# A change to a kernel

A Trainium2 kernel in raw Bass. Each change is traced through the code before it is run; then its result is given, and at the end why.

## The inputs

From the reference program:

~~~python
kernel_name = 'mk_dlrm_tower_d1_rec_r8_2ba5e7'
~~~

The reference program's inputs, by name, type and shape:

~~~text
dense_ctx: float32 [512, 16]
ids: int32 [512, 39]
tbl_0: float32 [1000, 16]
tbl_1: float32 [125000, 16]
tbl_2: float32 [1000, 16]
tbl_3: float32 [125000, 16]
tbl_4: float32 [12500, 16]
tbl_5: float32 [1000, 16]
tbl_6: float32 [125000, 16]
tbl_7: float32 [12500, 16]
tbl_8: float32 [1250, 16]
tbl_9: float32 [12500, 16]
tbl_10: float32 [125000, 16]
tbl_11: float32 [125000, 16]
tbl_12: float32 [12500, 16]
tbl_13: float32 [125000, 16]
tbl_14: float32 [1000, 16]
tbl_15: float32 [12500, 16]
tbl_16: float32 [1250, 16]
tbl_17: float32 [12500, 16]
tbl_18: float32 [1250, 16]
tbl_19: float32 [125000, 16]
tbl_20: float32 [1250, 16]
tbl_21: float32 [125000, 16]
tbl_22: float32 [125000, 16]
tbl_23: float32 [12500, 16]
tbl_24: float32 [125000, 16]
tbl_25: float32 [1250, 16]
tbl_26: float32 [1000, 16]
tbl_27: float32 [12500, 16]
tbl_28: float32 [125000, 16]
tbl_29: float32 [1250, 16]
tbl_30: float32 [125000, 16]
tbl_31: float32 [12500, 16]
tbl_32: float32 [1250, 16]
tbl_33: float32 [1250, 16]
tbl_34: float32 [1250, 16]
tbl_35: float32 [1000, 16]
tbl_36: float32 [1000, 16]
tbl_37: float32 [1000, 16]
tbl_38: float32 [125000, 16]
W_top1: float32 [272, 512]
b_top1: float32 [512]
W_top2: float32 [512, 256]
b_top2: float32 [256]
W_top3: float32 [256, 1]
L0_rec_W0: float32 [1, 1521, 128]
L0_rec_W1: float32 [1, 4992, 128]
~~~

## The kernel

This version passes the check below.

~~~python
from contextlib import ExitStack
import numpy as np
import concourse.bass as bass
from concourse import mybir
ALU = mybir.AluOpType
ACT = mybir.ActivationFunctionType
F32 = mybir.dt.float32
F32R = mybir.dt.float32r
BF16 = mybir.dt.bfloat16
I32 = mybir.dt.int32
P = 128
FIELDS = 39
DIM = 16
BATCH = 512
HALF = 20
UNIT = 64
UNITS = BATCH // UNIT
BLOCK = 32
BLOCKS = BATCH // BLOCK
GROUP = 128
GROUPS = BATCH // GROUP
COLS = BLOCK * DIM
SUB = P // DIM
SUBS = BLOCK // SUB
WIDE = FIELDS + 1
TILES = 6
LEFT = FIELDS * (FIELDS + 1) // 2 - TILES * P
QUAD = 32
H1, H2 = 512, 256
def first_of_pair():
    return [p % FIELDS for p in range(P)]
def pair_tiles():
    first = first_of_pair()
    room = {i: TILES * first.count(i) for i in range(FIELDS)}
    partners = {i: [i] if i >= LEFT else [] for i in range(FIELDS)}
    need = {i: room[i] - len(partners[i]) for i in range(FIELDS)}
    open_fields = list(range(FIELDS))
    while open_fields:
        open_fields.sort(key=lambda i: (need[i], i))
        v = open_fields.pop(0)
        wins = need[v]
        for n, w in enumerate(open_fields):
            if n < wins:
                partners[v].append(w)
            else:
                partners[w].append(v)
                need[w] -= 1
        assert 0 <= wins <= len(open_fields)
    assert all(len(partners[i]) == room[i] for i in range(FIELDS))
    tiles = []
    for _ in range(TILES):
        tiles.append([partners[i].pop() for i in first])
    return tiles
def part_row(field, part):
    return 64 * (field // HALF) + part * HALF + field % HALF
def selections():
    sel = np.zeros((P, TILES + 2, P), np.float32)
    back = np.zeros((P, WIDE), np.float32)
    tiles = [first_of_pair(), *pair_tiles()]
    for n, fields in enumerate(tiles):
        for p, i in enumerate(fields):
            for part in range(3):
                sel[part_row(i, part), n, p] = 1
    for i in range(LEFT):
        for quadrant in range(4):
            for part in range(3):
                sel[part_row(i, part), TILES + 1, QUAD * quadrant + i] = 1
    for i in range(FIELDS):
        for part in range(3):
            back[part_row(i, part), i] = 1
    return sel, back
def pair_rows():
    first, none = first_of_pair(), FIELDS * FIELDS
    ij = np.full((TILES + 1, P), none)
    ji = np.full((TILES + 1, P), none)
    for t, second in enumerate(pair_tiles()):
        for p, (i, j) in enumerate(zip(first, second)):
            ij[t, p] = i * FIELDS + j
            if i != j:
                ji[t, p] = j * FIELDS + i
    for quadrant in range(4):
        for i in range(LEFT):
            ij[TILES, QUAD * quadrant + i] = i * FIELDS + i
    return ij, ji
def build(nc, table, ids, offsets, w0_ij, w0_ji, w1, sel, back, ident, dense, wt1, bt1, wt2, bt2, wt3, out):
    ctx = ExitStack()
    with ctx:
        def sb(name, shape, dt=F32):
            return ctx.enter_context(nc.sbuf_tensor(name, shape, dt))
        def bank(name, shape=(P, COLS), dt=F32):
            return ctx.enter_context(nc.psum_tensor(name, list(shape), dt))
        def sem(name):
            return ctx.enter_context(nc.semaphore(name))
        NPROD, NPART = 4, 6
        ids_sb = sb("ids_sb", [P, UNITS, HALF], I32)
        off_sb = sb("off_sb", [P, HALF], I32)
        rows = sb("rows", [P, UNITS, HALF], I32)
        gathered = sb("gathered", [P, 2, HALF, DIM])
        rest = sb("rest", [P, HALF, DIM])
        parts = sb("parts", [P, 2, DIM, 64], BF16)
        turned = sb("turned", [P, 2, UNIT * DIM], BF16)
        sel_f = sb("sel_f", [P, TILES + 2, P])
        sel_sb = sb("sel_sb", [P, TILES + 2, P], BF16)
        back_f = sb("back_f", [P, WIDE])
        back_sb = sb("back_sb", [P, WIDE], BF16)
        ident_f = sb("ident_f", [P, P])
        ident_b = sb("ident_b", [P, P], BF16)
        w0a = sb("w0a", [P, TILES + 1, P])
        w0b = sb("w0b", [P, TILES + 1, P])
        w0_hi = sb("w0_hi", [P, TILES + 1, P], F32R)
        w0_lo = sb("w0_lo", [P, TILES, P], F32R)
        first = sb("first", [P, 2, COLS])
        prod = sb("prod", [P, NPROD, COLS])
        prod_hi = sb("prod_hi", [P, NPART, COLS], F32R)
        prod_lo = sb("prod_lo", [P, NPART, COLS], F32R)
        square = sb("square", [P, 2, COLS])
        square_parts = sb("square_parts", [P, 2, COLS], F32R)
        x1 = sb("x1", [P, COLS])
        turned_hi = sb("turned_hi", [P, 2, SUBS, P], F32R)
        turned_lo = sb("turned_lo", [P, 2, SUBS, P], F32R)
        columns = sb("columns", [P, 2, UNIT // SUB, 2, WIDE], F32R)
        diag = sb("diag", [P, 2, SUBS, 2, SUB * WIDE], F32R)
        dots = sb("dots", [P, 2, WIDE, GROUP])
        w1_sb = sb("w1_sb", [P, FIELDS, P])
        dense_sb = sb("dense_sb", [P, GROUPS, DIM])
        dense_t = sb("dense_t", [DIM, BATCH])
        wt1_sb = sb("wt1_sb", [P, 2, H1])
        wtd_sb = sb("wtd_sb", [DIM, H1])
        wt2_sb = sb("wt2_sb", [P, H1 // P, H2])
        wt3_sb = sb("wt3_sb", [P, H2 // P])
        bt1_sb = sb("bt1_sb", [P, H1 // P])
        bt2_sb = sb("bt2_sb", [P, H2 // P])
        z2 = sb("z2", [P, GROUP])
        h1 = sb("h1", [P, H1 // P, GROUP])
        h2 = sb("h2", [P, H2 // P, GROUP])
        y = sb("y", [1, BATCH])
        copies = [bank(f"copies{i}") for i in range(3)]
        sums = [bank(f"sums{i}") for i in range(2)]
        ring = [bank(f"ring{i}") for i in range(2)]
        tower = bank("tower")
        ids_in = sem("ids_in")
        w0_in = sem("w0_in")
        sel_in = sem("sel_in")
        w1_in = sem("w1_in")
        ring_low = sem("ring_low")
        tower_in = sem("tower_in")
        ready = sem("ready")
        zeroed = sem("zeroed")
        rows_ready = sem("rows_ready")
        unit_in = [sem(f"unit_in{i}") for i in range(2)]
        rest_step = sem("rest_step")
        parts_ready = sem("parts_ready")
        ring_full = sem("ring_full")
        ring_drained = sem("ring_drained")
        copied = sem("copied")
        first_ready = sem("first_ready")
        prod_ready = sem("prod_ready")
        hi_ready = sem("hi_ready")
        lo_ready = sem("lo_ready")
        squared = sem("squared")
        square_hi = sem("square_hi")
        square_ready = sem("square_ready")
        tile_used = sem("tile_used")
        square_used = sem("square_used")
        sums_stored = sem("sums_stored")
        diag_in = [sem(f"diag_in{i}") for i in range(2)]
        tower_full = sem("tower_full")
        tower_drained = sem("tower_drained")
        stored = sem("stored")
        steps = [0, 1, 2, 3, "S", 4, 5]
        copy_order = [("first", 0), ("second", 0, 0), ("second", 0, 1), ("second", 0, 2)]
        copies_before = {}
        for k in range(BLOCKS):
            for step, new in ((0, [("second", k, 3)]),
                              (1, [("squares", k), ("second", k, 4)]),
                              (2, [("first", k + 1), ("second", k, 5)]),
                              (3, [("second", k + 1, 0)]),
                              (4, [("second", k + 1, 1)]),
                              (5, [("second", k + 1, 2)])):
                copies_before[k, step] = [x for x in new if x[1] < BLOCKS]
                copy_order += copies_before[k, step]
        copy_no = {what: n for n, what in enumerate(copy_order)}
        ring_order = [("dense", 0), ("field", 0, 0), ("field", 0, 1), ("columns", 0)]
        ring_after = {}
        for k in range(BLOCKS + 1):
            for step, new in ((0, [("field", k // 2 + 1, 0), ("field", k // 2 + 1, 1)]),
                              (1, [("x1", k - 1)]),
                              (3, [("dot", k - 1, 0)]),
                              ("S", [("dot", k - 1, 1)]),
                              (4, [("dot", k - 1, 2), ("columns", k // 2 + 1)]),
                              (5, [("dot", k - 1, 3)])):
                ring_after[k, step] = [x for x in new if (k > 0 if x[0] in ("x1", "dot") else k % 2 and k < BLOCKS - 1)]
                ring_order += ring_after[k, step]
        ring_no = {what: n for n, what in enumerate(ring_order)}
        low_no = {what: n for n, what in enumerate(x for x in ring_order if x[0] in ("columns", "x1"))}
        NMLP = 4
        tower_fills, tower_stores = {}, {}
        for g in range(GROUPS - 1):
            k = 4 * (g + 1)
            for n, (dk, step) in enumerate(((2, 4), (3, 1), (3, 4), (4, 1))):
                tower_fills[k + dk, step] = (g, n)
            for n, (dk, step) in enumerate(((3, 0), (3, 2), (3, 5), (4, 2))):
                tower_stores[k + dk, step] = (g, n)
        def by_sub(of):
            return of[:, 0:UNIT // SUB * WIDE].rearrange("p (s i) -> p s i", i=WIDE)
        block = ctx.enter_context(nc.Block())
        @block.sync
        def _(sp):
            for f, n in ((0, HALF), (1, FIELDS - HALF)):
                sp.dma_start(ids_sb[64 * f:64 * f + 64, :, 0:n],
                             ids.rearrange("(u b) i -> b u i", b=UNIT)[:, :, HALF * f:HALF * f + n]).then_inc(ids_in, 16)
            sp.dma_start(off_sb[:], offsets).then_inc(ids_in, 16)
            sp.dma_start(sel_f[:], sel).then_inc(sel_in, 16)
            sp.dma_start(back_f[:], back).then_inc(sel_in, 16)
            sp.dma_start(ident_f[:], ident).then_inc(sel_in, 16)
            sp.dma_start(w0a[:], w0_ij).then_inc(w0_in, 16)
            sp.dma_start(w0b[:], w0_ji).then_inc(w0_in, 16)
            sp.dma_start(dense_sb[:], dense.rearrange("(g b) d -> b g d", b=GROUP)).then_inc(tower_in, 16)
            sp.dma_start(wt1_sb[:], wt1[0:2 * P, :].rearrange("(k p) n -> p k n", p=P)).then_inc(tower_in, 16)
            sp.dma_start(wtd_sb[:], wt1[2 * P:2 * P + DIM, :]).then_inc(tower_in, 16)
            sp.dma_start(wt2_sb[:], wt2.rearrange("(k p) n -> p k n", p=P)).then_inc(tower_in, 16)
            sp.dma_start(wt3_sb[:], wt3).then_inc(tower_in, 16)
            sp.dma_start(bt1_sb[:], bt1).then_inc(tower_in, 16)
            sp.dma_start(bt2_sb[:], bt2).then_inc(tower_in, 16)
            sp.dma_start(w1_sb[:], w1.rearrange("(i j) h -> j i h", i=FIELDS)).then_inc(w1_in, 16)
            sp.wait_ge(zeroed, 4)
            for k in range(BLOCKS):
                u, s0 = k // 2, SUBS * (k % 2)
                sp.wait_ge(ring_low, low_no["columns", u] + 1)
                if k >= 2:
                    sp.wait_ge(ring_full, ring_no["dot", k - 2, SUBS - 1] + 1)
                for b in range(SUB):
                    sp.dma_start(diag[DIM * b:DIM * b + DIM, k % 2, :, :, WIDE * b:WIDE * b + WIDE].bitcast(F32),
                                 columns[DIM * b:DIM * b + DIM, u % 2, s0:s0 + SUBS, :, :].bitcast(F32))\
                        .then_inc(diag_in[k % 2], 16)
            sp.wait_ge(tower_drained, NMLP * GROUPS)
            sp.dma_start(out.rearrange("b o -> o b"), y[:]).then_inc(stored, 16)
            sp.wait_ge(stored, 16)
        @block.gpsimd
        def _(pool):
            pool.memset(gathered[64:P, :, HALF - 1, :], 0.0).then_inc(zeroed, 1)
            pool.wait_ge(zeroed, 1)
            pool.memset(columns[:, :, :, 0, FIELDS:WIDE].bitcast(F32), 1.0).then_inc(zeroed, 1)
            pool.wait_ge(zeroed, 2)
            pool.memset(columns[:, :, :, 1, FIELDS:WIDE].bitcast(F32), 0.0).then_inc(zeroed, 1)
            pool.wait_ge(zeroed, 3)
            pool.memset(diag[:].bitcast(F32), 0.0).then_inc(zeroed, 1)
            pool.wait_ge(rows_ready, 2)
            for u in range(UNITS):
                if u >= 2:
                    pool.wait_ge(parts_ready, u - 1)
                for q in range(HALF):
                    n = P if HALF + q < FIELDS else UNIT
                    pool.indirect_dma_start(
                        gathered[0:n, u % 2, q, :], None, table,
                        bass.IndirectOffsetOnAxis(ap=rows[0:n, u, q:q + 1], axis=0)).then_inc(unit_in[u % 2], 16)
        @block.vector
        def _(dve):
            nc.vector.memset(ids_sb[64:P, :, HALF - 1:HALF], 0).then_inc(rows_ready, 1)
            dve.wait_ge(rows_ready, 1)
            dve.wait_ge(ids_in, 48)
            nc.vector.tensor_tensor(rows[:], ids_sb[:], off_sb[:].unsqueeze(1).broadcast_to([P, UNITS, HALF]),
                                    ALU.add).then_inc(rows_ready, 1)
            nc.vector.memset(parts[:, :, :, 3 * HALF:64], 0.0).then_inc(ready, 1)
            dve.wait_ge(sel_in, 48)
            nc.vector.tensor_copy(sel_sb[:], sel_f[:]).then_inc(ready, 1)
            nc.vector.tensor_copy(back_sb[:], back_f[:]).then_inc(ready, 1)
            nc.vector.tensor_copy(ident_b[:], ident_f[:]).then_inc(ready, 1)
            dve.wait_ge(w0_in, 32)
            nc.vector.tensor_tensor(w0a[:], w0a[:], w0b[:], ALU.add).then_inc(ready, 1)
            dve.wait_ge(ready, 5)
            nc.vector.tensor_copy(w0_hi[:], w0a[:]).then_inc(ready, 1)
            dve.wait_ge(ready, 6)
            nc.vector.tensor_tensor(w0_lo[:], w0a[:, 0:TILES, :], w0_hi[:, 0:TILES, :], ALU.subtract).then_inc(ready, 1)
            for quadrant in (1, 3):
                q0 = QUAD * quadrant
                nc.vector.tensor_tensor(w0_hi[q0:q0 + QUAD, TILES, :], w0a[q0:q0 + QUAD, TILES, :],
                                        w0_hi[q0:q0 + QUAD, TILES, :], ALU.subtract).then_inc(ready, 1)
            def split(u, step):
                g = gathered[:, u % 2, :, :].rearrange("p q d -> p d q")
                r = rest[:].rearrange("p q d -> p d q")
                high, middle, low = (parts[:, u % 2, :, HALF * n:HALF * n + HALF] for n in range(3))
                if step == 0:
                    dve.wait_ge(unit_in[u % 2], 16 * HALF * (u // 2 + 1))
                    if u == 0:
                        dve.wait_ge(zeroed, 1)
                    if u >= 2:
                        dve.wait_ge(ring_full, ring_no["field", u - 2, 1] + 1)
                    nc.vector.tensor_copy(high, g).then_inc(rest_step, 1)
                if step == 1:
                    dve.wait_ge(rest_step, 3 * u + 1)
                    nc.vector.tensor_tensor(r, g, high, ALU.subtract).then_inc(rest_step, 1)
                if step == 2:
                    dve.wait_ge(rest_step, 3 * u + 2)
                    nc.vector.tensor_copy(middle, r).then_inc(rest_step, 1)
                if step == 3:
                    dve.wait_ge(rest_step, 3 * u + 3)
                    nc.vector.tensor_tensor(low, r, middle, ALU.subtract).then_inc(parts_ready, 1)
            def product(m):
                k, t = divmod(m, TILES)
                n = copy_no["second", k, t]
                dve.wait_ge(first_ready, k + 1)
                dve.wait_ge(copied, n + 1)
                if m >= NPROD:
                    dve.wait_ge(lo_ready, m - NPROD + 1)
                nc.vector.tensor_tensor(prod[:, m % NPROD, :], first[:, k % 2, :], copies[n % 3][:], ALU.mult)\
                    .then_inc(prod_ready, 1)
            def low(m):
                dve.wait_ge(hi_ready, m + 1)
                if m >= NPART:
                    dve.wait_ge(tile_used, m - NPART + 1)
                nc.vector.tensor_tensor(prod_lo[:, m % NPART, :], prod[:, m % NPROD, :],
                                        prod_hi[:, m % NPART, :], ALU.subtract).then_inc(lo_ready, 1)
            def square_low(k):
                dve.wait_ge(square_hi, k + 1)
                half = square_parts[64:P, k % 2, :]
                nc.vector.tensor_tensor(half, square[64:P, k % 2, :], half, ALU.subtract).then_inc(square_ready, 1)
            def columns_low(u):
                n = ring_no["columns", u]
                dve.wait_ge(ring_drained, n + 1)
                if u >= 2:
                    dve.wait_ge(diag_in[1], 16 * SUB * (u - 1))
                nc.vector.tensor_tensor(columns[:, u % 2, :, 1, 0:FIELDS], by_sub(ring[n % 2])[:, :, 0:FIELDS],
                                        columns[:, u % 2, :, 0, 0:FIELDS], ALU.subtract).then_inc(ring_low, 1)
            def turned_low(k):
                n = ring_no["x1", k]
                dve.wait_ge(ring_drained, n + 1)
                if k >= 2:
                    dve.wait_ge(ring_full, ring_no["dot", k - 2, SUBS - 1] + 1)
                nc.vector.tensor_tensor(turned_lo[:, k % 2, :, :], ring[n % 2][:].rearrange("p (s h) -> p s h", h=P),
                                        turned_hi[:, k % 2, :, :], ALU.subtract).then_inc(ring_low, 1)
            def after(k, step):
                for what in ring_after.get((k, step), []):
                    if what[0] == "columns":
                        columns_low(what[1])
                    if what[0] == "x1":
                        turned_low(what[1])
            for step in range(4):
                split(0, step)
            columns_low(0)
            before = None
            product(0)
            product(1)
            for k in range(BLOCKS):
                for step in steps:
                    if step == "S":
                        square_low(k)
                    else:
                        m = TILES * k + step
                        if m + 2 < TILES * BLOCKS:
                            product(m + 2)
                        low(m)
                        if k % 2 == 0 and k < BLOCKS - 2 and step >= 4:
                            split(k // 2 + 1, 2 * (step - 4))
                            split(k // 2 + 1, 2 * (step - 4) + 1)
                    if before:
                        after(*before)
                    before = (k, step)
            after(*before)
            for step in steps:
                after(BLOCKS, step)
        @block.scalar
        def _(act):
            def store_field(u, half):
                n = ring_no["field", u, half]
                act.wait_ge(ring_full, n + 1)
                p0 = 64 * half
                if u >= 2 and half == 0:
                    act.wait_ge(copied, max(copy_no["second", 2 * u - 3, TILES - 1], copy_no["squares", 2 * u - 3]) + 1)
                    act.wait_ge(ring_full, ring_no["columns", u - 2] + 1)
                src = ring[n % 2][:].bitcast(BF16)[p0:p0 + 64, :].rearrange("p (d b) -> p b d", d=DIM)
                nc.scalar.copy(turned[p0:p0 + 64, u % 2, :].rearrange("p (b d) -> p b d", d=DIM), src)\
                    .then_inc(ring_drained, 1)
            def store_columns(u):
                n = ring_no["columns", u]
                act.wait_ge(ring_full, n + 1)
                if u >= 2:
                    act.wait_ge(diag_in[1], 16 * SUB * (u - 1))
                nc.scalar.copy(columns[:, u % 2, :, 0, 0:FIELDS], by_sub(ring[n % 2])[:, :, 0:FIELDS])\
                    .then_inc(ring_drained, 1)
            def store_first(k):
                n = copy_no["first", k]
                act.wait_ge(copied, n + 1)
                if k >= 2:
                    act.wait_ge(prod_ready, TILES * (k - 1))
                nc.scalar.copy(first[:, k % 2, :], copies[n % 3][:]).then_inc(first_ready, 1)
            def high(m):
                act.wait_ge(prod_ready, m + 1)
                if m >= NPART:
                    act.wait_ge(tile_used, m - NPART + 1)
                    act.wait_ge(lo_ready, m - NPART + 1)
                nc.scalar.copy(prod_hi[:, m % NPART, :], prod[:, m % NPROD, :]).then_inc(hi_ready, 1)
            def square_both(k):
                n = copy_no["squares", k]
                act.wait_ge(copied, n + 1)
                if k >= 2:
                    act.wait_ge(square_ready, k - 1)
                    act.wait_ge(square_used, k - 1)
                nc.scalar.activation(square[:, k % 2, :], copies[n % 3][:], ACT.Square).then_inc(squared, 1)
                act.wait_ge(squared, k + 1)
                nc.scalar.copy(square_parts[:, k % 2, :], square[:, k % 2, :]).then_inc(square_hi, 1)
            def store_x1(k):
                act.wait_ge(tile_used, TILES * (k + 1))
                if k:
                    act.wait_ge(ring_full, ring_no["x1", k - 1] + 1)
                nc.scalar.copy(x1[:], sums[k % 2][:]).then_inc(sums_stored, 1)
            def store_turned(k):
                n = ring_no["x1", k]
                act.wait_ge(ring_full, n + 1)
                if k >= 2:
                    act.wait_ge(ring_full, ring_no["dot", k - 2, SUBS - 1] + 1)
                nc.scalar.copy(turned_hi[:, k % 2, :, :], ring[n % 2][:].rearrange("p (s h) -> p s h", h=P))\
                    .then_inc(ring_drained, 1)
            def store_dots(k, s):
                n = ring_no["dot", k, s]
                g, at = divmod(k * BLOCK + s * SUB, GROUP)
                act.wait_ge(ring_full, n + 1)
                if g >= 2 and at == 0:
                    act.wait_ge(tower_full, NMLP * (g - 2) + 2)
                nc.scalar.copy(dots[:, g % 2, :, at:at + SUB].rearrange("p i b -> p b i"),
                               ring[n % 2][:, 0:SUB * WIDE].rearrange("p (b i) -> p b i", i=WIDE))\
                    .then_inc(ring_drained, 1)
            def tower_step(g, step):
                act.wait_ge(tower_full, NMLP * g + step + 1)
                if step == 0:
                    last = nc.scalar.copy(z2[:], tower[:, 0:GROUP])
                if step == 1:
                    for n in range(H1 // P):
                        last = nc.scalar.activation(h1[:, n, :], tower[:, GROUP * n:GROUP * n + GROUP], ACT.Relu,
                                                    bias=bt1_sb[:, n:n + 1])
                if step == 2:
                    for n in range(H2 // P):
                        last = nc.scalar.activation(h2[:, n, :], tower[:, GROUP * n:GROUP * n + GROUP], ACT.Relu,
                                                    bias=bt2_sb[:, n:n + 1])
                if step == 3:
                    last = nc.scalar.copy(y[:, GROUP * g:GROUP * g + GROUP], tower[0:1, 0:GROUP])
                last.then_inc(tower_drained, 1)
            act.wait_ge(ring_full, 1)
            nc.scalar.copy(dense_t[:], ring[0][0:DIM, :]).then_inc(ring_drained, 1)
            store_field(0, 0)
            store_field(0, 1)
            store_first(0)
            store_columns(0)
            def after(k, step):
                if step == 5 and k < BLOCKS:
                    store_x1(k)
                for what in copies_before.get((k, step), []):
                    if what[0] == "first":
                        store_first(what[1])
                    if what[0] == "squares":
                        square_both(what[1])
                for what in ring_after[k, step] if (k, step) in ring_after else []:
                    {"field": store_field, "columns": store_columns, "x1": store_turned, "dot": store_dots}[what[0]](*what[1:])
                if (k, step) in tower_stores:
                    tower_step(*tower_stores[k, step])
            high(0)
            high(1)
            for k in range(BLOCKS):
                for step in steps:
                    if step != "S" and TILES * k + step + 2 < TILES * BLOCKS:
                        high(TILES * k + step + 2)
                    after(k, step)
            for step in steps:
                after(BLOCKS, step)
            for step in range(NMLP):
                tower_step(GROUPS - 1, step)
        @block.tensor
        def _(pe):
            def free_ring(n):
                if n >= 2:
                    was = ring_order[n - 2]
                    if was in low_no:
                        pe.wait_ge(ring_low, low_no[was] + 1)
                    else:
                        pe.wait_ge(ring_drained, n - 1)
            def turn_dense():
                pe.wait_ge(tower_in, 16 * 7)
                pe.wait_ge(ready, 4)
                for g in range(GROUPS):
                    mm = pe.transpose(ring[0][0:DIM, GROUP * g:GROUP * g + GROUP], dense_sb[:, g, :], ident_f[:])
                mm.then_inc(ring_full, 1)
            def turn_fields(u, half):
                n = ring_no["field", u, half]
                pe.wait_ge(parts_ready, u + 1)
                free_ring(n)
                p0 = 64 * half
                to = ring[n % 2][:].bitcast(BF16)
                for d in range(DIM):
                    mm = pe.transpose(to[p0:p0 + 64, UNIT * d:UNIT * d + UNIT], parts[p0:p0 + 64, u % 2, d, :],
                                      ident_b[p0:p0 + 64, p0:p0 + 64])
                mm.then_inc(ring_full, 1)
            def fields_by_column(u):
                pe.wait_ge(ring_drained, ring_no["field", u, 1] + 1)
                n = ring_no["columns", u]
                free_ring(n)
                for s in range(UNIT // SUB):
                    mm = pe.matmul(ring[n % 2][:, WIDE * s:WIDE * s + WIDE], turned[:, u % 2, P * s:P * s + P], back_sb[:],
                                   start=True, stop=True)
                mm.then_inc(ring_full, 1)
            def copy_rows(what):
                n = copy_no[what]
                kind, k = what[0:2]
                e = {"first": 0, "second": 1 + what[-1], "squares": TILES + 1}[kind]
                if kind == "first":
                    pe.wait_ge(ring_drained, ring_no["field", k // 2, 1] + 1)
                if n >= 3:
                    was = copy_order[n - 3]
                    if was[0] == "first":
                        pe.wait_ge(first_ready, was[1] + 1)
                    elif was[0] == "second":
                        pe.wait_ge(prod_ready, TILES * was[1] + was[2] + 1)
                    else:
                        pe.wait_ge(squared, was[1] + 1)
                at = COLS * (k % 2)
                pe.matmul(copies[n % 3][:], sel_sb[:, e, :], turned[:, k // 2 % 2, at:at + COLS],
                          start=True, stop=True).then_inc(copied, 1)
            def add_tile(k, t):
                m = TILES * k + t
                if t == 0 and k >= 2:
                    pe.wait_ge(sums_stored, k - 1)
                pe.wait_ge(lo_ready, m + 1)
                hi, lo = prod_hi[:, m % NPART, :], prod_lo[:, m % NPART, :]
                to = sums[k % 2][:]
                pe.matmul(to, w0_hi[:, t, :], hi, start=(t == 0), stop=False)
                pe.matmul(to, w0_hi[:, t, :], lo, start=False, stop=False)
                pe.matmul(to, w0_lo[:, t, :], hi, start=False, stop=(t == TILES - 1)).then_inc(tile_used, 1)
            def add_squares(k):
                pe.wait_ge(square_ready, k + 1)
                pe.matmul(sums[k % 2][:], w0_hi[:, TILES, :], square_parts[:, k % 2, :], start=False, stop=False)\
                    .then_inc(square_used, 1)
            def turn_x1(k):
                pe.wait_ge(sums_stored, k + 1)
                n = ring_no["x1", k]
                free_ring(n)
                for s in range(SUBS):
                    mm = pe.transpose(ring[n % 2][:, P * s:P * s + P], x1[:, P * s:P * s + P], ident_f[:])
                mm.then_inc(ring_full, 1)
            def dot(k, s):
                n = ring_no["dot", k, s]
                pe.wait_ge(ring_low, low_no["x1", k] + 1)
                pe.wait_ge(diag_in[k % 2], 16 * SUB * (k // 2 + 1))
                free_ring(n)
                to = ring[n % 2][:, 0:SUB * WIDE]
                hi, lo = turned_hi[:, k % 2, s, :], turned_lo[:, k % 2, s, :]
                pe.matmul(to, hi, diag[:, k % 2, s, 0, :], start=True, stop=False)
                pe.matmul(to, hi, diag[:, k % 2, s, 1, :], start=False, stop=False)
                pe.matmul(to, lo, diag[:, k % 2, s, 0, :], start=False, stop=True).then_inc(ring_full, 1)
            def second_layer(g, i0, i1):
                for i in range(i0, min(i1, FIELDS)):
                    if i == 0:
                        pe.wait_ge(w1_in, 16)
                        if g:
                            pe.wait_ge(tower_drained, NMLP * g)
                        pe.wait_ge(ring_drained, ring_no["dot", 4 * g + 3, SUBS - 1] + 1)
                    mm = pe.matmul(tower[:, 0:GROUP], w1_sb[:, i, :], dots[:, g % 2, i, :],
                                   start=(i == 0), stop=(i == FIELDS - 1))
                    if i == FIELDS - 1:
                        mm.then_inc(tower_full, 1)
            def tower_step(g, step):
                pe.wait_ge(tower_drained, NMLP * g + step)
                if step == 1:
                    if g == 0:
                        pe.wait_ge(ring_drained, 1)
                    for n in range(H1 // P):
                        to, cols = tower[:, GROUP * n:GROUP * n + GROUP], slice(P * n, P * n + P)
                        pe.matmul(to, wt1_sb[:, 0, cols], dots[:, g % 2, FIELDS, :], start=True, stop=False)
                        pe.matmul(to, wt1_sb[:, 1, cols], z2[:], start=False, stop=False)
                        mm = pe.matmul(to, wtd_sb[:, cols], dense_t[:, GROUP * g:GROUP * g + GROUP],
                                       start=False, stop=True)
                if step == 2:
                    for n in range(H2 // P):
                        for j in range(H1 // P):
                            mm = pe.matmul(tower[:, GROUP * n:GROUP * n + GROUP], wt2_sb[:, j, P * n:P * n + P],
                                           h1[:, j, :], start=(j == 0), stop=(j == H1 // P - 1))
                if step == 3:
                    for j in range(H2 // P):
                        mm = pe.matmul(tower[0:1, 0:GROUP], wt3_sb[:, j:j + 1], h2[:, j, :],
                                       start=(j == 0), stop=(j == H2 // P - 1))
                mm.then_inc(tower_full, 1)
            turn_dense()
            turn_fields(0, 0)
            turn_fields(0, 1)
            for what in copy_order[:4]:
                copy_rows(what)
            fields_by_column(0)
            pe.wait_ge(ready, 9)
            fill = {"field": turn_fields, "columns": fields_by_column, "x1": turn_x1, "dot": dot}
            for k in range(BLOCKS + 1):
                g, kk = divmod(k, GROUP // BLOCK)
                for n, step in enumerate(steps):
                    for what in copies_before.get((k, step), []):
                        copy_rows(what)
                    if k < BLOCKS:
                        if step == "S":
                            add_squares(k)
                        else:
                            add_tile(k, step)
                    for what in ring_after.get((k, step), []):
                        fill[what[0]](*what[1:])
                    if g and kk in (1, 2):
                        at = 3 * (len(steps) * (kk - 1) + n)
                        second_layer(g - 1, at, at + 3)
                    if tower_fills.get((k, step), (0, 0))[1]:
                        tower_step(*tower_fills[k, step])
            second_layer(GROUPS - 1, 0, FIELDS)
            for step in (1, 2, 3):
                tower_step(GROUPS - 1, step)
def kernel(dense_ctx, ids, W_top1, b_top1, W_top2, b_top2, W_top3, L0_rec_W0, L0_rec_W1, **tables):
    import concourse.bacc as bacc
    from concourse.bass_utils import run_bass_kernel_spmd
    tabs = [np.asarray(tables[f"tbl_{i}"]) for i in range(FIELDS)]
    starts = np.cumsum([0] + [t.shape[0] for t in tabs])[:FIELDS]
    offsets = np.zeros((P, HALF), np.int32)
    for i in range(FIELDS):
        offsets[64 * (i // HALF):64 * (i // HALF) + 64, i % HALF] = starts[i]
    sel, back = selections()
    ij, ji = pair_rows()
    w0 = np.concatenate([np.asarray(L0_rec_W0)[0], np.zeros((1, P), np.float32)])
    arrays = {
        "table": np.concatenate(tabs),
        "ids": np.asarray(ids),
        "offsets": offsets,
        "w0_ij": np.ascontiguousarray(w0[ij.T]),
        "w0_ji": np.ascontiguousarray(w0[ji.T]),
        "w1": np.asarray(L0_rec_W1)[0],
        "sel": sel,
        "back": back,
        "ident": np.eye(P, dtype=np.float32),
        "dense": np.asarray(dense_ctx),
        "wt1": np.asarray(W_top1),
        "bt1": np.ascontiguousarray(np.asarray(b_top1).reshape(-1, P).T),
        "wt2": np.asarray(W_top2),
        "bt2": np.ascontiguousarray(np.asarray(b_top2).reshape(-1, P).T),
        "wt3": np.ascontiguousarray(np.asarray(W_top3).reshape(-1, P).T),
    }
    nc = bacc.Bacc("TRN2", target_bir_lowering=False, num_devices=1)
    args = {n: nc.dram_tensor(n, a.shape, mybir.dt.from_np(a.dtype), kind="ExternalInput").ap() for n, a in arrays.items()}
    out = nc.dram_tensor("out", (BATCH, 1), F32, kind="ExternalOutput").ap()
    build(nc, **args, out=out)
    return run_bass_kernel_spmd(nc, [arrays], core_ids=[0]).results[0]["out"]
~~~

## The check

Each version is built for the chip and then run in the instruction-level simulator with its race detector on. The run must end, and the outputs must be finite and agree with the reference within bounds. A version can fail by a data race, a semaphore race, a deadlock, NaN or inf, wrong values, a read of memory that it has not written, or a refusal by the build. The simulator fills memory that was never written with NaN and refuses most reads of bytes that still belong to an earlier tile.

## Change 1, to the kernel above

~~~diff
--- before.py
+++ after.py
@@ -82,7 +82,7 @@
         for i in range(LEFT):
             ij[TILES, QUAD * quadrant + i] = i * FIELDS + i
     return ij, ji
-def build(nc, table, ids, offsets, w0_ij, w0_ji, w1, sel, back, ident, dense, wt1, bt1, wt2, bt2, wt3, out):
+def build(nc, table, ids, w0_ij, w0_ji, w1, sel, back, ident, dense, wt1, bt1, wt2, bt2, wt3, out):
     ctx = ExitStack()
     with ctx:
         def sb(name, shape, dt=F32):
@@ -92,8 +92,8 @@
         def sem(name):
             return ctx.enter_context(nc.semaphore(name))
         NPROD, NPART = 4, 6
-        ids_sb = sb("ids_sb", [P, UNITS, HALF], I32)
-        off_sb = sb("off_sb", [P, HALF], I32)
+        WARM_AFTER, WARM = 12, 26
+        ids_sb = sb("ids_sb", [P, UNITS + 1, HALF], I32)
         rows = sb("rows", [P, UNITS, HALF], I32)
         gathered = sb("gathered", [P, 2, HALF, DIM])
         rest = sb("rest", [P, HALF, DIM])
@@ -167,49 +167,54 @@
         tower_full = sem("tower_full")
         tower_drained = sem("tower_drained")
         stored = sem("stored")
+        LATE = 1
         steps = [0, 1, 2, 3, "S", 4, 5]
         copy_order = [("first", 0), ("second", 0, 0), ("second", 0, 1), ("second", 0, 2)]
         copies_before = {}
         for k in range(BLOCKS):
+            late = k == LATE
             for step, new in ((0, [("second", k, 3)]),
                               (1, [("squares", k), ("second", k, 4)]),
-                              (2, [("first", k + 1), ("second", k, 5)]),
-                              (3, [("second", k + 1, 0)]),
-                              (4, [("second", k + 1, 1)]),
-                              (5, [("second", k + 1, 2)])):
+                              (2, [("first", k + 1)] * (not late) + [("second", k, 5)]),
+                              (3, [("second", k + 1, 0)] * (not late)),
+                              (4, [("first", k + 1), ("second", k + 1, 0)] if late else [("second", k + 1, 1)]),
+                              (5, [("second", k + 1, 1)] * late + [("second", k + 1, 2)])):
                 copies_before[k, step] = [x for x in new if x[1] < BLOCKS]
                 copy_order += copies_before[k, step]
         copy_no = {what: n for n, what in enumerate(copy_order)}
         ring_order = [("dense", 0), ("field", 0, 0), ("field", 0, 1), ("columns", 0)]
         ring_after = {}
         for k in range(BLOCKS + 1):
-            for step, new in ((0, [("field", k // 2 + 1, 0), ("field", k // 2 + 1, 1)]),
+            late = k == LATE
+            fields, columns_of = [("field", k // 2 + 1, 0), ("field", k // 2 + 1, 1)], [("columns", k // 2 + 1)]
+            for step, new in ((0, fields * (not late)),
                               (1, [("x1", k - 1)]),
                               (3, [("dot", k - 1, 0)]),
-                              ("S", [("dot", k - 1, 1)]),
-                              (4, [("dot", k - 1, 2), ("columns", k // 2 + 1)]),
-                              (5, [("dot", k - 1, 3)])):
+                              ("S", [("dot", k - 1, 1)] + fields * late),
+                              (4, [("dot", k - 1, 2)] + columns_of * (not late)),
+                              (5, [("dot", k - 1, 3)] + columns_of * late)):
                 ring_after[k, step] = [x for x in new if (k > 0 if x[0] in ("x1", "dot") else k % 2 and k < BLOCKS - 1)]
                 ring_order += ring_after[k, step]
         ring_no = {what: n for n, what in enumerate(ring_order)}
         low_no = {what: n for n, what in enumerate(x for x in ring_order if x[0] in ("columns", "x1"))}
         NMLP = 4
-        tower_fills, tower_stores = {}, {}
+        tower_fills, tower_stores, spread = {}, {}, {}
         for g in range(GROUPS - 1):
             k = 4 * (g + 1)
-            for n, (dk, step) in enumerate(((2, 4), (3, 1), (3, 4), (4, 1))):
+            spread[g] = 3 if g == GROUPS - 2 else 2
+            fills, stores = (((2, 4), (3, 1), (3, 4), (4, 1)), ((3, 0), (3, 2), (3, 5), (4, 2)))
+            if g < GROUPS - 2:
+                fills, stores = (((3, 5), (4, 1), (4, 4), (5, 0)), ((4, 0), (4, 3), (4, 5), (5, 1)))
+            for n, (dk, step) in enumerate(fills):
                 tower_fills[k + dk, step] = (g, n)
-            for n, (dk, step) in enumerate(((3, 0), (3, 2), (3, 5), (4, 2))):
+            for n, (dk, step) in enumerate(stores):
                 tower_stores[k + dk, step] = (g, n)
         def by_sub(of):
             return of[:, 0:UNIT // SUB * WIDE].rearrange("p (s i) -> p s i", i=WIDE)
         block = ctx.enter_context(nc.Block())
         @block.sync
         def _(sp):
-            for f, n in ((0, HALF), (1, FIELDS - HALF)):
-                sp.dma_start(ids_sb[64 * f:64 * f + 64, :, 0:n],
-                             ids.rearrange("(u b) i -> b u i", b=UNIT)[:, :, HALF * f:HALF * f + n]).then_inc(ids_in, 16)
-            sp.dma_start(off_sb[:], offsets).then_inc(ids_in, 16)
+            sp.dma_start(ids_sb[:], ids).then_inc(ids_in, 16)
             sp.dma_start(sel_f[:], sel).then_inc(sel_in, 16)
             sp.dma_start(back_f[:], back).then_inc(sel_in, 16)
             sp.dma_start(ident_f[:], ident).then_inc(sel_in, 16)
@@ -245,7 +250,7 @@
             pool.memset(columns[:, :, :, 1, FIELDS:WIDE].bitcast(F32), 0.0).then_inc(zeroed, 1)
             pool.wait_ge(zeroed, 3)
             pool.memset(diag[:].bitcast(F32), 0.0).then_inc(zeroed, 1)
-            pool.wait_ge(rows_ready, 2)
+            pool.wait_ge(rows_ready, 1)
             for u in range(UNITS):
                 if u >= 2:
                     pool.wait_ge(parts_ready, u - 1)
@@ -256,10 +261,9 @@
                         bass.IndirectOffsetOnAxis(ap=rows[0:n, u, q:q + 1], axis=0)).then_inc(unit_in[u % 2], 16)
         @block.vector
         def _(dve):
-            nc.vector.memset(ids_sb[64:P, :, HALF - 1:HALF], 0).then_inc(rows_ready, 1)
-            dve.wait_ge(rows_ready, 1)
-            dve.wait_ge(ids_in, 48)
-            nc.vector.tensor_tensor(rows[:], ids_sb[:], off_sb[:].unsqueeze(1).broadcast_to([P, UNITS, HALF]),
+            dve.wait_ge(ids_in, 16)
+            nc.vector.tensor_tensor(rows[:], ids_sb[:, 0:UNITS, :],
+                                    ids_sb[:, UNITS:UNITS + 1, :].broadcast_to([P, UNITS, HALF]),
                                     ALU.add).then_inc(rows_ready, 1)
             nc.vector.memset(parts[:, :, :, 3 * HALF:64], 0.0).then_inc(ready, 1)
             dve.wait_ge(sel_in, 48)
@@ -350,7 +354,10 @@
                         if m + 2 < TILES * BLOCKS:
                             product(m + 2)
                         low(m)
-                        if k % 2 == 0 and k < BLOCKS - 2 and step >= 4:
+                        if k == LATE and step in (1, 2):
+                            split(1, 2 * (step - 1))
+                            split(1, 2 * (step - 1) + 1)
+                        if k % 2 == 0 and 0 < k < BLOCKS - 2 and step >= 4:
                             split(k // 2 + 1, 2 * (step - 4))
                             split(k // 2 + 1, 2 * (step - 4) + 1)
                     if before:
@@ -445,12 +452,14 @@
                 if step == 5 and k < BLOCKS:
                     store_x1(k)
                 for what in copies_before.get((k, step), []):
-                    if what[0] == "first":
+                    if what[0] == "first" and k != LATE:
                         store_first(what[1])
                     if what[0] == "squares":
                         square_both(what[1])
                 for what in ring_after[k, step] if (k, step) in ring_after else []:
                     {"field": store_field, "columns": store_columns, "x1": store_turned, "dot": store_dots}[what[0]](*what[1:])
+                if (k, step) == (LATE, "S"):
+                    store_first(k + 1)
                 if (k, step) in tower_stores:
                     tower_step(*tower_stores[k, step])
             high(0)
@@ -578,6 +587,9 @@
                                        start=(j == 0), stop=(j == H2 // P - 1))
                 mm.then_inc(tower_full, 1)
             turn_dense()
+            pe.wait_ge(unit_in[0], 16 * WARM_AFTER)
+            for _ in range(WARM):
+                pe.matmul(tower[:], sel_sb[:, 0, :], sel_sb[:, 0:COLS // P, :], start=True, stop=True)
             turn_fields(0, 0)
             turn_fields(0, 1)
             for what in copy_order[:4]:
@@ -597,9 +609,9 @@
                             add_tile(k, step)
                     for what in ring_after.get((k, step), []):
                         fill[what[0]](*what[1:])
-                    if g and kk in (1, 2):
-                        at = 3 * (len(steps) * (kk - 1) + n)
-                        second_layer(g - 1, at, at + 3)
+                    if g and kk and k < BLOCKS:
+                        at = spread[g - 1] * (len(steps) * (kk - 1) + n)
+                        second_layer(g - 1, at, at + spread[g - 1])
                     if tower_fills.get((k, step), (0, 0))[1]:
                         tower_step(*tower_fills[k, step])
             second_layer(GROUPS - 1, 0, FIELDS)
@@ -610,16 +622,17 @@
     from concourse.bass_utils import run_bass_kernel_spmd
     tabs = [np.asarray(tables[f"tbl_{i}"]) for i in range(FIELDS)]
     starts = np.cumsum([0] + [t.shape[0] for t in tabs])[:FIELDS]
-    offsets = np.zeros((P, HALF), np.int32)
-    for i in range(FIELDS):
-        offsets[64 * (i // HALF):64 * (i // HALF) + 64, i % HALF] = starts[i]
+    indices = np.zeros((2, UNIT, UNITS + 1, HALF), np.int32)
+    for f, n in ((0, HALF), (1, FIELDS - HALF)):
+        of = np.asarray(ids)[:, HALF * f:HALF * f + n]
+        indices[f, :, :UNITS, :n] = of.reshape(UNITS, UNIT, n).transpose(1, 0, 2)
+        indices[f, :, UNITS, :n] = starts[HALF * f:HALF * f + n]
     sel, back = selections()
     ij, ji = pair_rows()
     w0 = np.concatenate([np.asarray(L0_rec_W0)[0], np.zeros((1, P), np.float32)])
     arrays = {
         "table": np.concatenate(tabs),
-        "ids": np.asarray(ids),
-        "offsets": offsets,
+        "ids": indices.reshape(P, UNITS + 1, HALF),
         "w0_ij": np.ascontiguousarray(w0[ij.T]),
         "w0_ji": np.ascontiguousarray(w0[ji.T]),
         "w1": np.asarray(L0_rec_W1)[0],
~~~

### Trace

1. The hunks, in order.
 - `build` loses `offsets`; `off_sb` goes; `ids_sb` grows to `[P, UNITS + 1, HALF]`; constants `WARM_AFTER, WARM = 12, 26`.
 - `LATE = 1`: for block 1, `copy_order` and `ring_order` are rearranged (banks `copies`, `ring`).
 - `tower_fills`, `tower_stores` and the new `spread` retime the tower (bank `tower`, semaphores `tower_full`, `tower_drained`).
 - SP: one DMA into `ids_sb`. Pool: `rows_ready` 1 instead of 2. DVE: memset removed, `ids_in` 16, add from slice `UNITS`.
 - DVE: unit 1 split moves to block 1, steps 1 and 2. ACT: `store_first(2)` moves to block 1, step "S".
 - PE: wait on `unit_in[0]`, then 26 warm matmuls into `tower`; `second_layer` is spread over `kk` 1 to 3.
 - Host: `indices` packs ids and offsets.

2. Index load. `indices` has shape (2, 64, 9, 20), reshaped to (128, 9, 20), which matches `ids_sb`. Slices 0 to 7 are ids, slice 8 the starts; unused places are zero. One DMA gives `ids_in` 16, and `dve.wait_ge(ids_in, 16)` covers every byte. The removed memset's bytes are now zeros from the DMA. The add increments `rows_ready` to 1, and Pool waits for 1. The last gather has n = 64, and the upper half of that column is still zeroed by Pool's first memset. This closes.

3. Warm matmuls. Are the operands written? `turn_dense` waits `ready` 4, and the second increment is `sel_sb`. The moving operand is `sel_sb[:, 0:4, :]`, 512 bf16 columns; the output is 512 fp32, one bank. `tower` has no earlier user, and `second_layer(0, ...)` starts with `start=True` later on the same PE queue. The data side closes.

4. The wait `pe.wait_ge(unit_in[0], 16 * WARM_AFTER)` asks for 192, while unit 0 issues 20 gathers of 16 each, 320 in all, on one semaphore. Can different increments meet it? The Trainium skill's DMA page says an intermediate value does not tell which bytes have landed and that completions of DMAs sharing a semaphore mix. No data is read on the strength of this wait: `turn_fields` waits `parts_ready`. It remains a possible semaphore-race complaint, depending on how the detector treats gathers from one queue.

5. Copies around block 1. The numbers run ... s(1,3)=12, squares1=13, s(1,4)=14, s(1,5)=15, first2=16, s(2,0)=17, s(2,1)=18, s(2,2)=19. At step 4 PE issues first2, needing `squared` 2 (ACT, step 1) and the drain of field(1,1). Then s(2,0) needs `prod_ready` 11, which is product(10) in DVE step 2. At step 5 s(2,1) needs 12, from product(11) in step 3, and s(2,2) needs `first_ready` 3.

6. Does ACT hold that up? At "S" ACT runs dot(0,1), field(1,0), field(1,1), then `store_first(2)`, which waits `copied` 17. PE reaches first2 once `ring_drained` is 9, and ACT has made that increment just before. DVE product(12) in step 4 needs `first_ready` 3 and `copied` 18; PE issues s(2,0) before `add_tile(1, 4)`. No cycle.

7. Ring around block 1: x1(0)=4, dot(0,0)=5, dot(0,1)=6, fields=7 and 8, dot(0,2)=9, dot(0,3)=10, columns1=11, x1(1)=12. ACT drains in that same order. Field 7 needs `ring_drained` 6 (dot(0,0)), field 8 needs 7, dot(0,2) needs 8, columns1 needs 10. `parts_ready` 2 comes from `split(1, 3)` in DVE step 2, ahead of PE's "S" work. dot(1,0)=13 reuses columns1's bank behind `ring_low` 3, given by `columns_low(1)` in DVE block 2, step 0. `split(2, ...)` still runs in block 2. This part closes.

8. `second_layer` coverage. With `spread` 2 the 21 slots cover 42 ≥ 39 fields; field 38 falls at slot 19, `kk` 3, step 4. With `spread` 3 field 38 falls at slot 12, `kk` 2, step 4. Both precede their first store, at (4,0) and (3,0). No field is dropped.

9. Tower steps for g = 0, base k = 4. Fills: (7,5) as n=0, (8,1) n=1, (8,4) n=2, (9,0) n=3. Stores: (8,0), (8,3), (8,5), (9,1). Group 1's `second_layer` starts where? At k = 9, `divmod(9, 4)` is (2, 1), so g - 1 = 1, and at n = 0 `at = spread[1] * 0 = 0`. Thus `second_layer(1, 0, 2)` falls on (9, 0), the very step of group 0's last fill.

10. Which is first on PE in that step? The loop body has `second_layer(g - 1, at, at + spread[g - 1])` and only then `if tower_fills.get((k, step), (0, 0))[1]: tower_step(*tower_fills[k, step])`. In `second_layer`, i == 0 with g = 1 executes `pe.wait_ge(tower_drained, NMLP * g)`, that is 4.

11. What is `tower_drained` then? ACT adds one per `tower_step`. Group 0's steps 0, 1 and 2 bring it to 3. The fourth comes from ACT's `tower_step(0, 3)`, which begins `act.wait_ge(tower_full, NMLP * g + step + 1)`, that is 4.

12. What is `tower_full`? PE has given 1 after field 38 of group 0, then 2 and 3 at (8,1) and (8,4). The warm matmuls increment nothing. The fourth is `mm.then_inc(tower_full, 1)` of PE's `tower_step(0, 3)`, placed behind the blocked wait in the same instruction stream. No other line increments either semaphore, so PE waits for ACT and ACT for PE.

13. Does the earlier schedule clarify this? It put n=3 at (4,1), k = 8 step 1, well before k = 9. The new (5,0) lands on the next group's first slot. For g = 1 the same collision would occur at k = 13, as `fills` again uses (5,0) and `second_layer(2, 0, 3)` starts there.

14. Everything else then stalls: ACT stops at (9,1) or earlier, DVE runs out of copies from PE, and SP's final `sp.wait_ge(tower_drained, NMLP * GROUPS)` for 16 never passes.

15. Ranking. The cycle between `tower_drained` 4 and `tower_full` 4 at block 9, step 0 is certain on every schedule. The partial wait of step 4 comes earlier in the run but is only a possible complaint, and it protects no data. The LATE reordering and the index packing hold. The forecast is that the run hangs with PE at the first `second_layer(1, ...)` wait.

Verdict before the run: it deadlocks (chance of passing: 3 in 100).

### Result

The version failed with a semaphore race.

~~~text
SemaphoreRace: PE (I-2434) waits for semaphore $109 unit_in0 >= 192, which can be met by Pool (I-240) (incremented it to 16), Pool (I-243) (incremented it to 32), Pool (I-246) (incremented it to 48), Pool (I-249) (incremented it to 64), Pool (I-252) (incremented it to 80), Pool (I-255) (incremented it to 96), Pool (I-258) (incremented it to 112), Pool (I-261) (incremented it to 128), Pool (I-264) (incremented it to 144), Pool (I-267) (incremented it to 160), Pool (I-270) (incremented it to 176), Pool (I-273) (incremented it to 192) and also by Pool (I-264) (incremented it to 144), Pool (I-267) (incremented it to 160), Pool (I-270) (incremented it to 176), Pool (I-273) (incremented it to 192), Pool (I-276) (incremented it to 208), Pool (I-279) (incremented it to 224), Pool (I-282) (incremented it to 240), Pool (I-285) (incremented it to 256), Pool (I-288) (incremented it to 272), Pool (I-
~~~

## Trying a fix

Step 4 found it: PE's `unit_in0 >= 192` counts 12 of unit 0's 20 Pool gathers, and the others race; the message is cut. The first 12 need their own semaphore. Steps 9 to 12's hang remains: group 0's fourth fill and store must precede block 9, step 0.

~~~diff
--- before.py
+++ after.py
@@ -149,4 +149,5 @@
         rows_ready = sem("rows_ready")
         unit_in = [sem(f"unit_in{i}") for i in range(2)]
+        warm_in = sem("warm_in")
         rest_step = sem("rest_step")
         parts_ready = sem("parts_ready")
@@ -205,5 +206,5 @@
             fills, stores = (((2, 4), (3, 1), (3, 4), (4, 1)), ((3, 0), (3, 2), (3, 5), (4, 2)))
             if g < GROUPS - 2:
-                fills, stores = (((3, 5), (4, 1), (4, 4), (5, 0)), ((4, 0), (4, 3), (4, 5), (5, 1)))
+                fills, stores = (((3, 5), (4, 1), (4, 3), (4, 4)), ((4, 0), (4, 2), (4, "S"), (4, 5)))
             for n, (dk, step) in enumerate(fills):
                 tower_fills[k + dk, step] = (g, n)
@@ -259,5 +260,6 @@
                     pool.indirect_dma_start(
                         gathered[0:n, u % 2, q, :], None, table,
-                        bass.IndirectOffsetOnAxis(ap=rows[0:n, u, q:q + 1], axis=0)).then_inc(unit_in[u % 2], 16)
+                        bass.IndirectOffsetOnAxis(ap=rows[0:n, u, q:q + 1], axis=0))\
+                        .then_inc(warm_in if u == 0 and q < WARM_AFTER else unit_in[u % 2], 16)
         @block.vector
         def _(dve):
@@ -286,6 +288,7 @@
                 high, middle, low = (parts[:, u % 2, :, HALF * n:HALF * n + HALF] for n in range(3))
                 if step == 0:
-                    dve.wait_ge(unit_in[u % 2], 16 * HALF * (u // 2 + 1))
+                    dve.wait_ge(unit_in[u % 2], 16 * (HALF * (u // 2 + 1) - WARM_AFTER * (u % 2 == 0)))
                     if u == 0:
+                        dve.wait_ge(warm_in, 16 * WARM_AFTER)
                         dve.wait_ge(zeroed, 1)
                     if u >= 2:
@@ -588,5 +591,5 @@
                 mm.then_inc(tower_full, 1)
             turn_dense()
-            pe.wait_ge(unit_in[0], 16 * WARM_AFTER)
+            pe.wait_ge(warm_in, 16 * WARM_AFTER)
             for _ in range(WARM):
                 pe.matmul(tower[:], sel_sb[:, 0, :], sel_sb[:, 0:COLS // P, :], start=True, stop=True)
~~~

`warm_in` receives exactly 192, so PE's wait counts every increment. DVE waits for 192 there and for 128 on `unit_in[0]`, which covers all 20 gathers; later even units ask for 192 less than before. Group 0's last store at (8, 5) precedes PE's wait at (9, 0), and group 1's at (12, 5) precedes (13, 0). The main risks are a wrong count or another ordering fault in the rearranged block 1. Chance of passing: 87 in 100.

The patched version passed the check.

The run confirms that the patched version passes; it was not run on a chip. Twelve gathers now raise `warm_in` to exactly 192, and DVE waits for it and for the other 128, so the patch cures the race and keeps the early warm matmuls. The new `fills` and `stores` remove the hang of steps 9 to 12, at the price of closer tower steps for groups 0 and 1. No run tested that hunk alone.

## Why change 1 failed

The deciding rule is that a wait for at least a count of DMA increments may leave out an increment only if that increment is ordered after the wait or after the increments that it counted. The last eight gathers of unit 0 meet neither condition. Pool issues them without waiting for PE, and the Trainium skill's DMA page says that DMAs are not ordered in completion. Before the change only DVE waited on `unit_in`, for all 320 of unit 0, and unit 2's gathers stood behind `parts_ready`.

For this race only the checker objects: the warm matmuls read `sel_sb`, covered by `ready` 4 in `turn_dense`. They write `tower`, later restarted with `start=(i == 0)`. An early pass changes timing, not data.

The trace in hindsight. Step 4 found the line and the counts, 192 of 320, but left the complaint only possible, "depending on how the detector treats gathers from one queue". Step 15 then ranked it below the deadlock. The check lists a semaphore race among the failures, and this wait stands ahead of the main loop. The harmlessness of the data was allowed to lower its rank.

Steps 9 to 13 recount correctly. That deadlock follows from the code, but no run reached it; on a chip it would hang. Exchanging the two calls on PE at (9, 0) would not have been enough: ACT gives `tower_drained` 4 at (9, 1), behind `square_both(9)`, whose copy PE issues only at (9, 1). The patched version has group 0's last fill at (8, 4) and its last store at (8, 5), both before (9, 0).

To carry over. When a change adds a wait for part of the total on a semaphore that several DMAs raise, ask whether each increment left out is ordered after the wait or after the increments it counts. If one is ordered after neither, treat the wait as a semaphore race even where no data depends on it, and rank it by its place in the run before any later hang.
